# A change to a kernel

A Trainium2 kernel in raw Bass. Each change is traced through the code before it is run; then its result is given, and at the end why.

## The inputs

From the reference program:

~~~python
kernel_name = 'mk_vit_tower_d1_tok_img512_r4_a38f97'
~~~

The reference program's inputs, by name, type and shape:

~~~text
x: float32 [128, 64, 64, 3]
L0_tok_conv_w: float32 [16, 16, 15, 128]
L0_tok_conv_b: float32 [128]
L0_tok_gamma: float32 [128]
L0_tok_beta: float32 [128]
L0_tok_dense_w: float32 [128, 128]
L0_tok_dense_b: float32 [128]
L0_attn_wq: float32 [128, 128]
L0_attn_bq: float32 [128]
L0_attn_wk: float32 [128, 128]
L0_attn_bk: float32 [128]
L0_attn_wv: float32 [128, 128]
L0_attn_bv: float32 [128]
L0_attn_wg: float32 [128, 128]
L0_attn_bg: float32 [128]
L0_ffn_gate_w: float32 [64, 128]
L0_ffn_w1: float32 [64, 128, 64]
L0_ffn_w3: float32 [64, 128, 64]
L0_ffn_w2: float32 [64, 64, 128]
L0_ffn_sw1: float32 [128, 128]
L0_ffn_sw3: float32 [128, 128]
L0_ffn_sw2: float32 [128, 128]
~~~

## The kernel

This version passes the check below. Parts that the changes do not touch are left out, as marked.

~~~python
from contextlib import ExitStack
import numpy as np
import concourse.bass as bass
from concourse import mybir
F32 = mybir.dt.float32
BF16 = mybir.dt.bfloat16
I32 = mybir.dt.int32
U32 = mybir.dt.uint32
ALU = mybir.AluOpType
ACT = mybir.ActivationFunctionType
AX = mybir.AxisListType
P = 128
IMAGES, SIDE, CH = 128, 64, 3
PATCH = 16
GRID = SIDE // PATCH
T = GRID * GRID
TOKENS = IMAGES * T
NT = TOKENS // P
TG = 4
NG = NT // TG
GN = TG * P
TS = 2
NS = NT // TS
LATE = 5
GB = IMAGES // NG
KP = PATCH * PATCH * CH
NCH = KP // P
EDGE = PATCH * CH
HEADS = 8
HD = P // HEADS
QM = 4
NE = 64
TOPK = 2
CAP = 256
HID = 64
BLK = 128
EG = 4
NEG = NE // EG
NOV = 32
BIG = 1 << 20
LN_TOK, LN = 1e-3, 1e-5
ROUTE_SCALE = 2.5
ROWS = NE * CAP + NOV * BLK
assert (TOKENS * TOPK) // (BLK + 1) < NOV
def constants():
    ident = np.eye(P, dtype=np.float32)
    center = ident - np.float32(1.0 / P)
    gam = (1.0 - 2.0 ** (-5.0 - np.arange(HEADS, dtype=np.float32))).astype(np.float32)
    j, i = np.arange(P)[:, None], np.arange(P)[None, :]
    keep = (j // T == i // T) & (j >= i)
    decay = np.zeros((P, HEADS, P), np.float32)
# ... lines 52 to 54 left out
    before = (j < i).astype(np.float32)
# ... lines 56 to 60 left out
NC_CONST = 3 * P + 2 * NE + QM + HEADS * P
def tower(nc, xp, xe, wp, we, sq, w13, w2, vecs, rows, cst, out):
    ctx = ExitStack()
    with ctx:
        def sb(name, shape, dt=F32):
            return ctx.enter_context(nc.sbuf_tensor(name, shape, dt))
        def sem(name):
            return ctx.enter_context(nc.semaphore(name))
        buf = nc.dram_tensor("expert_rows", (ROWS, P), F32, kind="Internal").ap()
        C = sb("C", [P, NC_CONST])
# ... lines 71 to 75 left out
        head = C[:, 3 * P + 2 * NE:3 * P + 2 * NE + QM]
        decay = C[:, 3 * P + 2 * NE + QM:NC_CONST]
        V = sb("V", [P, 5])
        conv_b, gamma, beta, bq, bk = (V[:, n:n + 1] for n in range(5))
        R = sb("R", [P, 3 * P])
        vg_bias, dense_bias = R[:, 0:2 * P], R[:, 2 * P:3 * P]
        SQ = sb("SQ", [P, 8 * P + NE])
        dw, wq, wk, wvg, s1, s3, s2, gw = (SQ[:, a:b] for a, b in (
            (0, P), (P, 2 * P), (2 * P, 3 * P), (3 * P, 5 * P), (5 * P, 6 * P), (6 * P, 7 * P),
            (7 * P, 8 * P), (8 * P, 8 * P + NE)))
        WP = sb("WP", [P, 2, 5, NCH // 2, P])
        W = sb("W", [P, NCH, P])
        WE = sb("WE", [2 * EDGE, 2, P])
        gdw = sb("gdw", [P, P])
        WD = sb("WD", [P, P])
        betab = sb("betab", [P, P])
        cvec = sb("cvec", [P, P])
        bqm = sb("bqm", [P, QM])
        before = sb("before", [P, P], BF16)
        ones = sb("ones", [P, P], BF16)
        mhalf = sb("mhalf", [P, 1])
        FILLR = 16
        fill = sb("fill", [P, FILLR, P])
        XR = 8
        X = sb("X", [P, 2, NCH, GN])
        XE = sb("XE", [2 * EDGE, 2, 2, GN])
# ... lines 102 to 110 left out
        qm = sb("qm", [P, 2, QM, P])
        kT = sb("kT", [P, 2, 2, P])
        vg = sb("vg", [P, 4, 2 * P])
        ST = sb("ST", [P, 2, HEADS, P])
# ... lines 115 to 122 left out
        OH = sb("OH", [P, 4, TOPK, NE], BF16)
# ... lines 124 to 131 left out
        NW = 6
        NY = 4
# ... lines 134 to 138 left out
        hT = sb("hT", [P, 2, EG, BLK])
        ys = sb("ys", [P, NY, EG, P])
        shg = sb("shg", [P, TS * P])
        shT = sb("shT", [P, TS, P])
        ovv = sb("ovv", [P, NE])
        ovw = sb("ovw", [P, NE])
        ovl = sb("ovl", [P, NOV])
        ovf = sb("ovf", [P, NOV])
        ovrow = sb("ovrow", [P, NOV], I32)
        ovexp = sb("ovexp", [P, NOV], I32)
        ovm = sb("ovm", [P, NOV])
        ova = sb("ova", [P, NOV])
        ovc = sb("ovc", [P, 8])
        ovs = sb("ovs", [P, 1])
        ovn = sb("ovn", [P, 1], I32)
        pr = X[:, :, :, :].rearrange("p a c n -> p (a c n)")[:, 0:NT * TOPK * P].rearrange(
            "p (t k d) -> p t k d", t=NT, k=TOPK)
        bank = [ctx.enter_context(nc.psum_tensor(f"bank{n}", [P, 512], F32)) for n in range(8)]
        CONV, A, TR, QK, VG, S0, S1, O = bank
        XT = A, S1
        GU = bank[2:4]
        Y = bank[4:6]
        SH1, SH3 = CONV[:, 0:TS * P], CONV[:, TS * P:2 * TS * P]
        c_in, v_in, r_in, sq_in, we_in = sem("c_in"), sem("v_in"), sem("r_in"), sem("sq_in"), sem("we_in")
        wp_in = [sem("wp_in0"), sem("wp_in1")]
        x_in = [[sem(f"x_in{n}_{part}") for part in range(3)] for n in range(2)]
        filled_tile, filled, pr_zeroed = sem("filled_tile"), sem("filled"), sem("pr_zeroed")
        spare_filled = sem("spare_filled")
        ones_set, kT_zeroed = sem("ones_set"), sem("kT_zeroed")
        w_ready, wd_in_ready, wd_ps, wd_ready, cvec_ready, bqm_ready, before_ready = (sem(n) for n in (
            "w_ready", "wd_in_ready", "wd_ps", "wd_ready", "cvec_ready", "bqm_ready", "before_ready"))
        conv_ps, yT_ready = sem("conv_ps"), sem("yT_ready")
        y_ps, ystat, r1_ready, h_ready, hstat, r2_ready = (sem(n) for n in (
            "y_ps", "ystat", "r1_ready", "h_ready", "hstat", "r2_ready"))
        xn_ready, xnT_ps, xnT_ready = sem("xn_ready"), sem("xnT_ps"), sem("xnT_ready")
        qk_ps, vg_ps, qk_ready, vg_ready, g_ready = (sem(n) for n in (
            "qk_ps", "vg_ps", "qk_ready", "vg_ready", "g_ready"))
        s_ps, st_ready, av_ps, av_read, h2stat, r3_ready, h2_ready = (sem(n) for n in (
            "s_ps", "st_ready", "av_ps", "av_read", "h2stat", "r3_ready", "h2_ready"))
        xf_ready, x2T_ps, x2T_ready, lg_ps, th_ready, oh_ready = (sem(n) for n in (
            "xf_ready", "x2T_ps", "x2T_ready", "lg_ps", "th_ready", "oh_ready"))
        acc_ready, pos_ps, pos_read, slot_ready = (sem(n) for n in (
            "acc_ready", "pos_ps", "pos_read", "slot_ready"))
        sent = [sem(f"sent{n}") for n in range(XR)]
        dve_step, pool_step = sem("dve_step"), sem("pool_step")
        count_ps, list_ready = sem("count_ps"), sem("list_ready")
        xb_in = [sem(f"xb_in{n}") for n in range(NW + 1)]
        ew_in = [sem(f"ew_in{n}") for n in range(NW + 1)]
        xbT_ps, xbT_ready, gu_ps, gs_ready, hT_ready, ey_ps, ys_ready = (sem(n) for n in (
            "xbT_ps", "xbT_ready", "gu_ps", "gs_ready", "hT_ready", "ey_ps", "ys_ready"))
        put = [sem(f"put{n}") for n in range(NY)]
        sh_ps, shg_ready, shT_ready, so_ps, so_ready = (sem(n) for n in (
            "sh_ps", "shg_ready", "shT_ready", "so_ps", "so_ready"))
        pr_in = [sem(f"pr_in{n}") for n in range(NS)]
        fin_ready, stored = sem("fin_ready"), sem("stored")
        block = ctx.enter_context(nc.Block())
        NB = NEG + 1
        OVER = NEG - NY
        def group(i):
            return i if i < OVER else i - 1
        def loaded(i):
            return (NW, EG) if i == OVER else (group(i) % NW, group(i) // NW + 1)
        def run_before(g):
            return g + 1 if g < OVER else g + 2
        def stores(i):
            return sum(EG if j == OVER else 1 for j in range(i % NY, min(i, NB), NY))
        MORE = NOV // EG - 1
        LAST = NT + 5
        SHARED = [TG * (NG - 1) - 1 + p for p in range(LATE)]
        assert all(i >= TS * p + TS + 3 for p, i in enumerate(SHARED)) and SHARED[-1] + 1 < LAST
        FILLS = NE * CAP // P // FILLR
        SPARES = NOV * BLK // P // FILLR
        assert FILLS * FILLR * P == NE * CAP and SPARES * FILLR * P == NOV * BLK
        def first_blocks(g):
            return buf[g * EG * CAP:(g + 1) * EG * CAP].rearrange("(e s) w -> s e w", e=EG)[0:BLK]
        @block.sync
        def _(sp):
            HC = NCH // 2
            def load_group(g):
                if g >= 2:
                    sp.wait_ge(conv_ps, g - 1)
                for n in range(2):
                    if g == 0:
                        sp.dma_start(WP[:, n], wp[n]).then_inc(wp_in[n], 16)
                    sp.dma_start(X[:, g % 2, n * HC:(n + 1) * HC], xp[g, :, n * HC:(n + 1) * HC]
                                 ).then_inc(x_in[g % 2][n], 16)
                sp.dma_start(XE[:, g % 2], xe[g]).then_inc(x_in[g % 2][2], 16)
            load_group(0)
            sp.dma_start(WE[:, :, :], we.rearrange("(c k) d -> k c d", k=2 * EDGE)).then_inc(we_in, 16)
            sp.dma_start(V[:, :], vecs).then_inc(v_in, 16)
            sp.dma_start(SQ[:, :], sq).then_inc(sq_in, 16)
            sp.dma_start(C[:, :], cst).then_inc(c_in, 16)
            sp.dma_start(R[:, :], rows.partition_broadcast(P)).then_inc(r_in, 16)
            load_group(1)
            sp.wait_ge(filled_tile, 1)
            main = buf[0:NE * CAP].rearrange("(p r) w -> p r w", p=P)
            spare = buf[NE * CAP:].rearrange("(p r) w -> p r w", p=P)
            for n in range(FILLS):
                if n == 3:
                    load_group(2)
                sp.dma_start(main[:, n * FILLR:(n + 1) * FILLR], fill[:, :, :]).then_inc(filled, 16)
            load_group(3)
            for n in range(SPARES):
                sp.dma_start(spare[:, n * FILLR:(n + 1) * FILLR], fill[:, :, :]).then_inc(spare_filled, 16)
            def load_weights(g):
                if g >= NW:
                    sp.wait_ge(ey_ps, run_before(g - NW))
                sp.dma_start(w13s[:, g % NW], w13[g * EG:(g + 1) * EG].rearrange("e d n -> d e n")
                             ).then_inc(ew_in[g % NW], 16)
                sp.dma_start(w2s[HID:P, g % NW], w2[g * EG:(g + 1) * EG].rearrange("e d n -> d e n")
                             ).then_inc(ew_in[g % NW], 16)
            def load_rows(g):
                if g >= NW:
                    sp.wait_ge(xbT_ps, run_before(g - NW))
                sp.dma_start(xb[:, g % NW], first_blocks(g)).then_inc(xb_in[g % NW], 16)
            def load_overflow(n, e):
                row = sp.value_load(ovrow[0:1, bass.ds(n * EG + e, 1)], min_val=0,
                                    max_val=NE * CAP + (NOV - 1) * BLK)
                sp.dma_start(xb[:, NW, e], buf[bass.ds(row, BLK), :]).then_inc(xb_in[NW], 16)
                exp = sp.value_load(ovexp[0:1, bass.ds(n * EG + e, 1)], min_val=0, max_val=NE - 1)
                sp.dma_start(w13s[:, NW, e],
                             w13[bass.ds(exp, 1)].rearrange("e d n -> (e d) n")).then_inc(ew_in[NW], 16)
                sp.dma_start(w2s[HID:P, NW, e],
                             w2[bass.ds(exp, 1)].rearrange("e d n -> (e d) n")).then_inc(ew_in[NW], 16)
            for q in range(NW):
                load_weights(q)
            for n in range(XR):
                sp.wait_ge(sent[n], 16 * TOPK * (NT // XR))
            for q in range(NW):
                load_rows(q)
            sp.wait_ge(list_ready, 1)
            sp.wait_ge(spare_filled, 16 * SPARES)
            for g in range(NW, NEG):
                if (g - NW) % 2 == 0 and (g - NW) // 2 < EG:
                    load_overflow(0, (g - NW) // 2)
                load_weights(g)
                load_rows(g)
            more = sp.value_load(ovn[0:1, 0:1], min_val=0, max_val=NOV // EG - 1)
            for n in range(MORE):
                with sp.If(more > n):
                    sp.wait_ge(ey_ps, NB + n)
                    for e in range(EG):
                        load_overflow(n + 1, e)
            ov = out.rearrange("(t p) d -> p t d", p=P)
            for p in range(NS):
                sp.wait_ge(fin_ready, p + 1)
                sp.dma_start(ov[:, p * TS:(p + 1) * TS], h[:, p * TS:(p + 1) * TS]).then_inc(stored, 16)
            sp.wait_ge(stored, 16 * NS)
        @block.tensor
        def _(pe):
            HC = NCH // 2
            def conv(g, j):
                if j % HC == 0:
                    pe.wait_ge(x_in[g % 2][j // HC], 16 * (g // 2 + 1))
                    if g == 0 and j < NCH:
                        pe.wait_ge(w_ready, j // HC + 1)
                    if g == 0 and j == NCH:
                        pe.wait_ge(we_in, 16)
                if j == 0 and g >= 1:
                    pe.wait_ge(yT_ready, g)
                if j < NCH:
                    w, x = W[:, j], X[:, g % 2, j]
                else:
                    w, x = WE[:, j - NCH], XE[:, g % 2, j - NCH]
                mm = nc.tensor.matmul(CONV[:, :], w, x, start=(j == 0), stop=(j == NCH + 1))
                if j == NCH + 1:
                    mm.then_inc(conv_ps, 1)
            def embed(t):
                pe.wait_ge(yT_ready, t // TG + 1)
                if t >= 1:
                    pe.wait_ge(h_ready, t)
                y = yT[:, t // TG % 2, t % TG * P:(t % TG + 1) * P]
                nc.tensor.transpose(A[:, 0:P], y, ident)
                nc.tensor.matmul(A[:, P:2 * P], y, WD[:, :], start=True, stop=True).then_inc(y_ps, 1)
            def turn_xn(t):
                pe.wait_ge(xn_ready, t + 1)
                if t >= 4:
                    pe.wait_ge(x2T_ready, t - 3)
                nc.tensor.transpose(TR[:, 0:P], xn[:, t % 2], ident).then_inc(xnT_ps, 1)
            def project(t):
                pe.wait_ge(xnT_ready, t + 1)
                if t >= 1:
                    pe.wait_ge(qk_ready, t)
                nc.tensor.matmul(QK[:, 0:P], wq, xnT[:, t % 2], start=True, stop=True)
                nc.tensor.matmul(QK[:, P:2 * P], wk, xnT[:, t % 2], start=True, stop=True).then_inc(qk_ps, 1)
                if t >= 1:
                    pe.wait_ge(vg_ready, t)
                nc.tensor.matmul(VG[:, 0:2 * P], xnT[:, t % 2], wvg, start=True, stop=True).then_inc(vg_ps, 1)
            def scores(t):
                pe.wait_ge(qk_ready, t + 1)
                if t >= 1:
                    pe.wait_ge(st_ready, 2 * t)
                for n, s in enumerate((S0, S1)):
                    mm = nc.tensor.matmul(s[:, :], kT[:, t % 2, n], qm[:, t % 2].rearrange("p a i -> p (a i)"),
                                          start=True, stop=True)
                mm.then_inc(s_ps, 1)
            def attend(t, n):
                if n == 0:
                    pe.wait_ge(vg_ready, t + 1)
                    if t >= 2:
                        pe.wait_ge(th_ready, t - 1)
                pe.wait_ge(st_ready, 2 * t + n + 1)
                for hh in range(n * QM, (n + 1) * QM):
                    mm = nc.tensor.matmul(O[:, hh * HD:(hh + 1) * HD], ST[:, t % 2, hh],
                                          vg[:, t % 4, hh * HD:(hh + 1) * HD], start=True, stop=True)
                if n == 1:
                    mm.then_inc(av_ps, 1)
            def places(t):
                pe.wait_ge(oh_ready, t + 1)
# ... lines 348 to 350 left out
                if t >= 1:
                    pe.wait_ge(acc_ready, t)
                pe.wait_ge(av_read, min(t + 3, NT))
                pe.wait_ge(th_ready, t + 1)
                for k in range(TOPK):
                    mm = nc.tensor.matmul(O[:, 0:NE], before[:, :], OH[:, t % 4, k],
                                          start=(k == 0), stop=(t == 0 and k == TOPK - 1))
                if t >= 1:
                    mm = nc.tensor.matmul(O[:, 0:NE], ones[:, :], acc[:, t % 3], start=False, stop=True)
                mm.then_inc(pos_ps, 1)
            def turn_xf(t):
                pe.wait_ge(xf_ready, t + 1)
                pe.wait_ge(xnT_ready, min(t + 4, NT))
                nc.tensor.transpose(TR[:, 0:P], xrow[:, t % XR], ident).then_inc(x2T_ps, 1)
            def logits(t):
                pe.wait_ge(x2T_ready, t + 1)
                if t >= 1:
                    pe.wait_ge(pos_read, t)
                pe.wait_ge(av_read, min(t + 2, NT))
                nc.tensor.matmul(O[:, 0:NE], x2T[:, t], gw, start=True, stop=True).then_inc(lg_ps, 1)
            def shared_up(p):
                pe.wait_ge(x2T_ready, TS * (p + 1))
                if p == 0:
                    pe.wait_ge(yT_ready, NG)
                else:
                    pe.wait_ge(so_ready, p)
                x = x2T[:, p * TS:(p + 1) * TS].rearrange("p t n -> p (t n)")
                nc.tensor.matmul(SH1, s1, x, start=True, stop=True)
                nc.tensor.matmul(SH3, s3, x, start=True, stop=True).then_inc(sh_ps, 1)
            def shared_down(p):
                pe.wait_ge(shT_ready, p + 1)
                for n in range(TS):
                    mm = nc.tensor.matmul(SH1[:, n * P:(n + 1) * P], shT[:, n], s2, start=True, stop=True)
                mm.then_inc(so_ps, 1)
            for j in range(NCH + 2):
                conv(0, j)
            pe.wait_ge(c_in, 16)
            pe.wait_ge(sq_in, 16)
            pe.wait_ge(wd_in_ready, 1)
            nc.tensor.matmul(QK[:, 0:P], center, gdw[:, :], start=True, stop=True)
            nc.tensor.matmul(VG[:, 0:P], betab[:, :], dw, start=True, stop=True).then_inc(wd_ps, 1)
            pe.wait_ge(wd_ready, 1)
            pe.wait_ge(cvec_ready, 1)
            def conv_step(i, n):
                g, j = (i + 1) // TG + 1, 2 * ((i + 1) % TG) + n
                if i == 0:
                    conv(g, n)
                if g < NG:
                    conv(g, j)
            embed(0)
            for i in range(LAST):
                if 0 <= i - 2 < NT:
                    scores(i - 2)
                if 0 <= i - 4 < NT:
                    turn_xf(i - 4)
                if 0 <= i - 3 < NT:
                    attend(i - 3, 0)
                if i - 1 in SHARED:
                    shared_down(SHARED.index(i - 1))
                if 0 <= i - 1 < NT:
                    project(i - 1)
                if 0 <= i - 3 < NT:
                    attend(i - 3, 1)
                conv_step(i, 0)
                if i in SHARED:
                    shared_up(SHARED.index(i))
# ... lines 417 to 426 left out
            pe.wait_ge(pos_read, NT)
            nc.tensor.matmul(O[:, 0:NE], ones[:, :], acc[:, NT % 3], start=True, stop=True).then_inc(count_ps, 1)
            def turn_rows(q, u, v=0, first=False, back=2):
                if not first:
                    pe.wait_ge(xbT_ready, q - back + 1)
                for e in range(EG):
                    mm = nc.tensor.transpose(XT[u][:, e * BLK:(e + 1) * BLK], xb[:, v, e], ident)
                mm.then_inc(xbT_ps, 1)
            def gate_up(q, u, v=0, first=False, back=2):
                if not first:
                    pe.wait_ge(hT_ready, q - back + 1)
                pe.wait_ge(xbT_ready, q + 1)
                for e in range(EG):
                    mm = nc.tensor.matmul(GU[u][:, e * BLK:(e + 1) * BLK], w13s[:, v, e], xbT[:, u, e],
                                          start=True, stop=True)
                mm.then_inc(gu_ps, 1)
            def down(q, u, v=0, first=False, back=2):
                if not first:
                    pe.wait_ge(ys_ready, q - back + 1)
                pe.wait_ge(hT_ready, q + 1)
                for e in range(EG):
                    mm = nc.tensor.matmul(Y[u][:, e * P:(e + 1) * P], hT[HID:P, u, e], w2s[HID:P, v, e],
                                          start=True, stop=True)
                mm.then_inc(ey_ps, 1)
            for i in range(NB + 2):
                if i < NB:
# ... lines 453 to 474 left out
        def _(act):
            def evac_y(g):
                act.wait_ge(conv_ps, g + 1)
                if g == 0:
                    act.wait_ge(v_in, 16)
                if g >= 2:
                    act.wait_ge(y_ps, TG * (g - 1))
                nc.scalar.activation(yT[:, g % 2].rearrange("d (b p) -> d b p", p=T),
                                     CONV[:, :].rearrange("d (p b) -> d b p", p=T),
                                     ACT.Identity, bias=conv_b).then_inc(yT_ready, 1)
            def evac_xn(t):
                act.wait_ge(xnT_ps, t + 1)
                if t >= 2:
                    act.wait_ge(vg_ps, t - 1)
                nc.scalar.activation(xnT[:, t % 2], TR[:, 0:P], ACT.Copy).then_inc(xnT_ready, 1)
            def evac_qk(t):
# ... lines 491 to 494 left out
                if t >= 2:
                    act.wait_ge(s_ps, t - 1)
                for m in range(QM):
                    nc.scalar.activation(qm[:, t % 2, m], QK[:, 0:P], ACT.Identity,
                                         bias=bqm[:, m:m + 1], scale=head[:, m:m + 1])
                for n in range(2):
                    own = slice(n * P // 2, (n + 1) * P // 2)
                    ins = nc.scalar.activation(kT[own, t % 2, n], QK[own, P:2 * P], ACT.Identity, bias=bk[own])
                ins.then_inc(qk_ready, 1)
            def gates(t):
                act.wait_ge(vg_ready, t + 1)
                nc.scalar.activation(vg[:, t % 4, P:2 * P], vg[:, t % 4, P:2 * P], ACT.Silu).then_inc(g_ready, 1)
            def evac_xf(t):
                act.wait_ge(x2T_ps, t + 1)
                nc.scalar.activation(x2T[:, t], TR[:, 0:P], ACT.Copy).then_inc(x2T_ready, 1)
            def tanhs(t):
                act.wait_ge(lg_ps, t + 1)
                if t >= 2:
                    act.wait_ge(oh_ready, t - 1)
                nc.scalar.activation(th[:, t % 2], O[:, 0:NE], ACT.Tanh, scale=0.5).then_inc(th_ready, 1)
            def shared_gate(p):
                act.wait_ge(sh_ps, p + 1)
                if p >= 1:
                    act.wait_ge(shT_ready, p)
                nc.scalar.activation(shg[:, :], SH1, ACT.Silu).then_inc(shg_ready, 1)
# ... lines 520 to 536 left out
            def evac_rows(q, u, v=0, first=False, back=2):
                act.wait_ge(xbT_ps, q + 1)
                if not first:
                    act.wait_ge(gu_ps, q - back + 1)
                nc.scalar.activation(xbT[:, u].rearrange("p e s -> p (e s)"), XT[u][:, :], ACT.Copy
                                     ).then_inc(xbT_ready, 1)
            def gate(q, u, v=0, first=False, back=2):
                act.wait_ge(gu_ps, q + 1)
                if not first:
                    act.wait_ge(hT_ready, q - back + 1)
                nc.scalar.activation(gs[HID:P, u], GU[u][0:HID, :], ACT.Silu).then_inc(gs_ready, 1)
            for i in range(NB + 1):
                if i < NB:
                    evac_rows(i, i % 2, first=i < 2)
                if 0 <= i - 1 < NB:
                    gate(i - 1, (i - 1) % 2, first=i - 1 < 2)
            for p in range(LATE, NS):
                shared_gate(p)
            more = act.value_load(ovn[0:1, 0:1], min_val=0, max_val=NOV // EG - 1)
            for n in range(MORE):
                with act.If(more > n):
                    evac_rows(n + NB, 0, back=1)
                    gate(n + NB, 0, back=1)
        @block.vector
        def _(dve):
            steps = [0]
            def own(ins):
                steps[0] += 1
                ins.then_inc(dve_step, 1)
                dve.wait_ge(dve_step, steps[0])
            HC = NCH // 2
            for n in range(2):
                dve.wait_ge(wp_in[n], 16)
                c = slice(n * HC, (n + 1) * HC)
                own(nc.vector.tensor_tensor(W[:, c], WP[:, n, 0], WP[:, n, 1], ALU.add))
                for s in range(2, 5):
                    ins = nc.vector.tensor_tensor(W[:, c], W[:, c], WP[:, n, s], ALU.add)
                    if s == 4:
                        ins.then_inc(w_ready, 1)
                    else:
                        own(ins)
            dve.wait_ge(v_in, 16)
            dve.wait_ge(sq_in, 16)
            nc.vector.tensor_scalar(gdw[:, :], dw, gamma, None, ALU.mult)
            nc.vector.tensor_copy(betab[:, :], beta.to_broadcast([P, P])).then_inc(wd_in_ready, 1)
            dve.wait_ge(c_in, 16)
            nc.vector.tensor_copy(before[:, :], before_f).then_inc(before_ready, 1)
            nc.vector.tensor_scalar(bqm[:, :], head, bq, None, ALU.mult).then_inc(bqm_ready, 1)
            dve.wait_ge(r_in, 16)
            dve.wait_ge(wd_ps, 1)
            nc.vector.tensor_tensor(cvec[:, :], VG[:, 0:P], dense_bias, ALU.add).then_inc(cvec_ready, 1)
            def step(ins):
                steps[0] += 1
                ins.then_inc(dve_step, 1)
                return steps[0]
# ... lines 592 to 636 left out
            def middle_steps(i):
                a, f = 0 <= i - 3 < NT, 0 <= i - 5 < NT
                t, u = i - 3, i - 5
                if a:
                    dve.wait_ge(av_ps, t + 1)
                    dve.wait_ge(g_ready, t + 1)
                    nc.vector.tensor_tensor(go[:, :], O[:, 0:P], vg[:, t % 4, P:2 * P], ALU.mult
                                            ).then_inc(av_read, 1)
                if a:
                    dve.wait_ge(av_read, t + 1)
                    nc.vector.tensor_tensor(h[:, t], h[:, t], go[:, :], ALU.add).then_inc(h2_ready, 1)
                if f:
# ... lines 649 to 670 left out
            def bias_vg(t):
                dve.wait_ge(vg_ps, t + 1)
                if t >= 4:
                    dve.wait_ge(av_ps, t - 3)
                nc.vector.tensor_tensor(vg[:, t % 4], VG[:, 0:2 * P], vg_bias, ALU.add).then_inc(vg_ready, 1)
            def norm_h(t):
                dve.wait_ge(r2_ready, t + 1)
                if t >= 2:
                    dve.wait_ge(xnT_ps, t - 1)
                nc.vector.tensor_scalar(xn[:, t % 2], h[:, t], mv2[:, t % 2, 0:1], rs2[:, t % 2],
                                        ALU.subtract, ALU.mult).then_inc(xn_ready, 1)
            def norm_h2(t):
                dve.wait_ge(r3_ready, t + 1)
                if t >= XR:
                    dve.wait_ge(sent[t % XR], 16 * TOPK * (t // XR))
                    dve.wait_ge(x2T_ps, t - XR + 1)
                nc.vector.tensor_scalar(xrow[:, t % XR], h[:, t], mv3[:, t % 2, 0:1], rs3[:, t % 2],
                                        ALU.subtract, ALU.mult).then_inc(xf_ready, 1)
            def decay_scores(t):
                dve.wait_ge(s_ps, t + 1)
                if t >= 2:
                    dve.wait_ge(av_ps, t - 1)
                for n, s in enumerate((S0, S1)):
                    nc.vector.tensor_tensor(
                        ST[:, t % 2, n * QM:(n + 1) * QM].rearrange("p a i -> p (a i)"), s[:, :],
                        decay[:, n * 512:(n + 1) * 512], ALU.mult).then_inc(st_ready, 1)
            def shared_hidden(p):
                dve.wait_ge(shg_ready, p + 1)
                if p >= 1:
                    dve.wait_ge(so_ps, p)
                nc.vector.tensor_tensor(shT[:, :].rearrange("p t n -> p (t n)"), SH3, shg[:, :],
                                        ALU.mult).then_inc(shT_ready, 1)
            def shared_add(p):
                dve.wait_ge(so_ps, p + 1)
                hp = h[:, p * TS:(p + 1) * TS].rearrange("p t n -> p (t n)")
                nc.vector.tensor_tensor(hp, SH1, hp, ALU.add).then_inc(so_ready, 1)
# ... lines 707 to 730 left out
            nc.vector.tensor_scalar(ovm[:, :], ovl[:, :], 0.5, None, ALU.is_gt)
            own(nc.vector.tensor_scalar(ova[:, :], expert[:, 0:NOV], -1.0, -float(BLK), ALU.add, ALU.mult))
            own(nc.vector.tensor_tensor(ovm[:, :], ovm[:, :], ova[:, :], ALU.mult))
            own(nc.vector.scalar_tensor_tensor(out=ovm[:, :], in0=expert[:, 0:NOV], scalar=float(BLK),
                                               in1=ovm[:, :], op0=ALU.mult, op1=ALU.add))
            nc.vector.scalar_tensor_tensor(out=ovrow[:, :], in0=ovf[:, :], scalar=float(CAP),
                                           in1=ovm[:, :], op0=ALU.mult, op1=ALU.add)
            nc.vector.tensor_scalar(ovexp[:, :], ovf[:, :], float(NE - 1), None, ALU.min)
            own(nc.vector.tensor_scalar(ovc[:, :], ovl[:, ::EG], 0.5, None, ALU.is_gt))
            own(nc.vector.tensor_reduce(ovs[:, :], ovc[:, 1:], AX.X, ALU.add))
            nc.vector.tensor_copy(ovn[:, :], ovs[:, :]).then_inc(list_ready, 1)
            def hidden(q, u, v=0, first=False, back=2):
                dve.wait_ge(gs_ready, q + 1)
                if not first:
                    dve.wait_ge(ey_ps, q - back + 1)
                nc.vector.tensor_tensor(hT[HID:P, u].rearrange("p e s -> p (e s)"), GU[u][HID:P, :],
                                        gs[HID:P, u], ALU.mult).then_inc(hT_ready, 1)
            def evac_out(q, u):
                dve.wait_ge(ey_ps, q + 1)
                z = q % NY if q < NB else 0
                if q >= NB:
                    dve.wait_ge(put[0], 16 * (stores(NY * NB) + (q - NB) * EG))
                elif q >= NY:
                    dve.wait_ge(put[z], 16 * stores(q))
                nc.vector.tensor_copy(ys[:, z].rearrange("p e n -> p (e n)"), Y[u][:, :]).then_inc(ys_ready, 1)
            for i in range(NB + 2):
                if 0 <= i - 1 < NB:
                    hidden(i - 1, (i - 1) % 2, first=i - 1 < 2)
                if 0 <= i - 2 < NB:
                    evac_out(i - 2, (i - 2) % 2)
            for p in range(LATE, NS):
                shared_hidden(p)
                shared_add(p)
            more = dve.value_load(ovn[0:1, 0:1], min_val=0, max_val=NOV // EG - 1)
            for n in range(MORE):
                with dve.If(more > n):
                    hidden(n + NB, 0, back=1)
                    evac_out(n + NB, 0)
            for p in range(NS):
                dve.wait_ge(pr_in[p], 16 * TOPK * TS)
# ... lines 771 to 781 left out
        def _(pool):
            steps = [0]
            def own(ins):
                steps[0] += 1
                ins.then_inc(pool_step, 1)
                pool.wait_ge(pool_step, steps[0])
            pool.memset(kT[:, :, :, :], 0.0).then_inc(kT_zeroed, 1)
            pool.memset(fill[:, :, :], 0.0).then_inc(filled_tile, 1)
            pool.memset(mhalf[:, :], -0.5)
# ... lines 791 to 793 left out
            def rstd(t, stat, eps, mv, ve, rs, ready):
                pool.wait_ge(stat, t + 1)
                own(pool.tensor_scalar(ve[:, t % 2], mv[:, t % 2, 1:2], 1.0, eps, ALU.mult, ALU.add))
                pool.tensor_tensor(rs[:, t % 2], ve[:, t % 2], mhalf[:, :], ALU.pow).then_inc(ready, 1)
            def accumulate(t):
                pool.wait_ge(oh_ready, t + 1)
                if t >= 2:
                    pool.wait_ge(pos_ps, t - 1)
                own(pool.tensor_tensor(acc[:, (t + 1) % 3], acc[:, t % 3], OH[:, t % 4, 0], ALU.add))
                pool.tensor_tensor(acc[:, (t + 1) % 3], acc[:, (t + 1) % 3], OH[:, t % 4, 1], ALU.add
                                   ).then_inc(acc_ready, 1)
                pool.wait_ge(acc_ready, t + 1)
            def send(t, k):
                pool.wait_ge(slot_ready, t + 1)
                pool.wait_ge(xf_ready, t + 1)
                if t == 0:
                    pool.wait_ge(filled, 16 * FILLS)
                pool.indirect_dma_start(
                    buf, bass.IndirectOffsetOnAxis(ap=slots[:, k, t:t + 1], axis=0),
                    xrow[:, t % XR], None, bounds_check=NE * CAP - 1, oob_is_err=False
                ).then_inc(sent[t % XR], 16)
            for i in range(LAST):
# ... lines 816 to 822 left out
                    rstd(i, hstat, LN, mv2, ve2, rs2, r2_ready)
                if 0 <= i - 6 < NT:
                    send(i - 6, 1)
                if 0 <= i - 3 < NT:
                    rstd(i - 3, h2stat, LN, mv3, ve3, rs3, r3_ready)
            for k in range(TOPK):
                send(NT - 1, k)
            pool.wait_ge(conv_ps, NG)
            pool.memset(pr[:, :, :, :], 0.0).then_inc(pr_zeroed, 1)
            def store_rows(q, z):
                pool.wait_ge(ys_ready, q + 1)
                if q < NB and q != OVER:
                    pool.dma_start(first_blocks(group(q)), ys[:, z]).then_inc(put[z], 16)
                else:
                    n = 0 if q == OVER else q - NB + 1
                    for e in range(EG):
                        row = pool.value_load(ovrow[0:1, bass.ds(n * EG + e, 1)], min_val=0,
                                              max_val=NE * CAP + (NOV - 1) * BLK)
                        pool.dma_start(buf[bass.ds(row, BLK), :], ys[:, z, e]).then_inc(put[z], 16)
            for q in range(NB):
                store_rows(q, q % NY)
            more = pool.value_load(ovn[0:1, 0:1], min_val=0, max_val=NOV // EG - 1)
            for n in range(MORE):
                with pool.If(more > n):
                    store_rows(n + NB, 0)
                    pool.wait_ge(put[0], 16 * (stores(NY * NB) + (n + 1) * EG))
            for z in range(NY):
                pool.wait_ge(put[z], 16 * stores(NY * NB + z))
            pool.wait_ge(pr_zeroed, 1)
            for t in range(NT):
                for k in range(TOPK):
                    pool.indirect_dma_start(
                        pr[:, t, k], None, buf,
                        bass.IndirectOffsetOnAxis(ap=slots[:, k, t:t + 1], axis=0),
                        bounds_check=NE * CAP - 1, oob_is_err=False).then_inc(pr_in[t // TS], 16)
def kernel(x, L0_tok_conv_w, L0_tok_conv_b, L0_tok_gamma, L0_tok_beta, L0_tok_dense_w, L0_tok_dense_b,
           L0_attn_wq, L0_attn_bq, L0_attn_wk, L0_attn_bk, L0_attn_wv, L0_attn_bv, L0_attn_wg, L0_attn_bg,
# ... lines 860 to 862 left out
    x = np.asarray(x)
    img = x.reshape(NG, GB, GRID, PATCH, GRID, PATCH, CH).transpose(0, 3, 5, 6, 2, 4, 1)
    xp = np.ascontiguousarray(img).reshape(NG, NCH, P, GN).transpose(0, 2, 1, 3)
    xe = np.zeros((NG, 4, EDGE, GRID, GRID, GB), x.dtype)
    xe[:, 0, :, 1:] = img[:, PATCH - 1].reshape(NG, EDGE, GRID, GRID, GB)[:, :, :-1]
    xe[:, 1, :, :-1] = img[:, 0].reshape(NG, EDGE, GRID, GRID, GB)[:, :, 1:]
    xe[:, 2, :, :, 1:] = img[:, :, PATCH - 1].reshape(NG, EDGE, GRID, GRID, GB)[:, :, :, :-1]
    xe[:, 3, :, :, :-1] = img[:, :, 0].reshape(NG, EDGE, GRID, GRID, GB)[:, :, :, 1:]
    xe = xe.reshape(NG, 2, 2 * EDGE, GN).transpose(0, 2, 1, 3)
    cw = np.asarray(L0_tok_conv_w).reshape(PATCH, PATCH, 5, CH, P)
    wp = np.zeros((5, PATCH, PATCH, CH, P), cw.dtype)
    wp[0] = cw[:, :, 0]
    wp[1, :, :-1] = cw[:, 1:, 1]
    wp[2, :, 1:] = cw[:, :-1, 2]
    wp[3, :-1] = cw[1:, :, 3]
    wp[4, 1:] = cw[:-1, :, 4]
    wp = wp.reshape(5, 2, NCH // 2, P, P).transpose(1, 3, 0, 2, 4)
    we = np.concatenate([cw[0, :, 3].reshape(EDGE, P), cw[PATCH - 1, :, 4].reshape(EDGE, P),
                         cw[:, 0, 1].reshape(EDGE, P), cw[:, PATCH - 1, 2].reshape(EDGE, P)])
    sq = np.concatenate([np.asarray(L0_tok_dense_w), np.asarray(L0_attn_wq).T, np.asarray(L0_attn_wk).T,
                         np.asarray(L0_attn_wv).T, np.asarray(L0_attn_wg).T, np.asarray(L0_ffn_sw1),
                         np.asarray(L0_ffn_sw3), np.asarray(L0_ffn_sw2), np.asarray(L0_ffn_gate_w).T], 1)
    w13 = np.concatenate([np.asarray(L0_ffn_w1), np.asarray(L0_ffn_w3)], 2)
    vecs = np.stack([np.asarray(v) for v in (L0_tok_conv_b, L0_tok_gamma, L0_tok_beta, L0_attn_bq, L0_attn_bk)], 1)
    rows = np.concatenate([np.asarray(L0_attn_bv), np.asarray(L0_attn_bg), np.asarray(L0_tok_dense_b)])
    cst = constants()
    nc = bacc.Bacc("TRN2", target_bir_lowering=False, num_devices=1)
    arrays, args = {}, []
    for name, a in (("xp", xp), ("xe", xe), ("wp", wp), ("we", we), ("sq", sq), ("w13", w13),
                    ("w2", np.asarray(L0_ffn_w2)), ("vecs", vecs), ("rows", rows), ("cst", cst)):
        a = np.ascontiguousarray(a)
        arrays[name] = a
        args.append(nc.dram_tensor(name, a.shape, mybir.dt.from_np(a.dtype), kind="ExternalInput").ap())
    res = nc.dram_tensor("out", (TOKENS, P), F32, kind="ExternalOutput").ap()
    tower(nc, *args, res)
    r = run_bass_kernel_spmd(nc, [arrays], core_ids=[0])
    return np.asarray(r.results[0]["out"]).reshape(IMAGES, T, P)
~~~

## The check

Each version is built for the chip and then run in the instruction-level simulator with its race detector on. The run must end, and the outputs must be finite and agree with the reference within bounds. A version can fail by a data race, a semaphore race, a deadlock, NaN or inf, wrong values, a read of memory that it has not written, or a refusal by the build. The simulator fills memory that was never written with NaN and refuses most reads of bytes that still belong to an earlier tile.

## Change 1, to the kernel above

~~~diff
--- before.py
+++ after.py
@@ -21,10 +21,12 @@
 GN = TG * P
 TS = 2
 NS = NT // TS
-LATE = 5
+LATE = 1
 GB = IMAGES // NG
 KP = PATCH * PATCH * CH
 NCH = KP // P
+NL = 3
+HC = NCH // NL
 EDGE = PATCH * CH
 HEADS = 8
 HD = P // HEADS
@@ -83,7 +85,7 @@
         dw, wq, wk, wvg, s1, s3, s2, gw = (SQ[:, a:b] for a, b in (
             (0, P), (P, 2 * P), (2 * P, 3 * P), (3 * P, 5 * P), (5 * P, 6 * P), (6 * P, 7 * P),
             (7 * P, 8 * P), (8 * P, 8 * P + NE)))
-        WP = sb("WP", [P, 2, 5, NCH // 2, P])
+        WP = sb("WP", [P, NL, 5, HC, P])
         W = sb("W", [P, NCH, P])
         WE = sb("WE", [2 * EDGE, 2, P])
         gdw = sb("gdw", [P, P])
@@ -159,9 +161,10 @@
         GU = bank[2:4]
         Y = bank[4:6]
         SH1, SH3 = CONV[:, 0:TS * P], CONV[:, TS * P:2 * TS * P]
-        c_in, v_in, r_in, sq_in, we_in = sem("c_in"), sem("v_in"), sem("r_in"), sem("sq_in"), sem("we_in")
-        wp_in = [sem("wp_in0"), sem("wp_in1")]
-        x_in = [[sem(f"x_in{n}_{part}") for part in range(3)] for n in range(2)]
+        c_in, decay_in, v_in, r_in, sq_in, we_in = (sem(n) for n in (
+            "c_in", "decay_in", "v_in", "r_in", "sq_in", "we_in"))
+        wp_in = [sem(f"wp_in{n}") for n in range(NL)]
+        x_in = [[sem(f"x_in{n}_{part}") for part in range(NL + 1)] for n in range(2)]
         filled_tile, filled, pr_zeroed = sem("filled_tile"), sem("filled"), sem("pr_zeroed")
         spare_filled = sem("spare_filled")
         ones_set, kT_zeroed = sem("ones_set"), sem("kT_zeroed")
@@ -186,7 +189,7 @@
         ew_in = [sem(f"ew_in{n}") for n in range(NW + 1)]
         xbT_ps, xbT_ready, gu_ps, gs_ready, hT_ready, ey_ps, ys_ready = (sem(n) for n in (
             "xbT_ps", "xbT_ready", "gu_ps", "gs_ready", "hT_ready", "ey_ps", "ys_ready"))
-        put = [sem(f"put{n}") for n in range(NY)]
+        put, put_over = [sem(f"put{n}") for n in range(NY)], sem("put_over")
         sh_ps, shg_ready, shT_ready, so_ps, so_ready = (sem(n) for n in (
             "sh_ps", "shg_ready", "shT_ready", "so_ps", "so_ready"))
         pr_in = [sem(f"pr_in{n}") for n in range(NS)]
@@ -201,7 +204,7 @@
         def run_before(g):
             return g + 1 if g < OVER else g + 2
         def stores(i):
-            return sum(EG if j == OVER else 1 for j in range(i % NY, min(i, NB), NY))
+            return sum(j != OVER for j in range(i % NY, min(i, NB), NY))
         MORE = NOV // EG - 1
         LAST = NT + 5
         SHARED = [TG * (NG - 1) - 1 + p for p in range(LATE)]
@@ -213,23 +216,23 @@
             return buf[g * EG * CAP:(g + 1) * EG * CAP].rearrange("(e s) w -> s e w", e=EG)[0:BLK]
         @block.sync
         def _(sp):
-            HC = NCH // 2
             def load_group(g):
                 if g >= 2:
                     sp.wait_ge(conv_ps, g - 1)
-                for n in range(2):
+                for n in range(NL):
                     if g == 0:
                         sp.dma_start(WP[:, n], wp[n]).then_inc(wp_in[n], 16)
                     sp.dma_start(X[:, g % 2, n * HC:(n + 1) * HC], xp[g, :, n * HC:(n + 1) * HC]
                                  ).then_inc(x_in[g % 2][n], 16)
-                sp.dma_start(XE[:, g % 2], xe[g]).then_inc(x_in[g % 2][2], 16)
+                sp.dma_start(XE[:, g % 2], xe[g]).then_inc(x_in[g % 2][NL], 16)
             load_group(0)
             sp.dma_start(WE[:, :, :], we.rearrange("(c k) d -> k c d", k=2 * EDGE)).then_inc(we_in, 16)
             sp.dma_start(V[:, :], vecs).then_inc(v_in, 16)
             sp.dma_start(SQ[:, :], sq).then_inc(sq_in, 16)
-            sp.dma_start(C[:, :], cst).then_inc(c_in, 16)
+            sp.dma_start(C[:, 0:NC_CONST - HEADS * P], cst[:, 0:NC_CONST - HEADS * P]).then_inc(c_in, 16)
             sp.dma_start(R[:, :], rows.partition_broadcast(P)).then_inc(r_in, 16)
             load_group(1)
+            sp.dma_start(decay, cst[:, NC_CONST - HEADS * P:]).then_inc(decay_in, 16)
             sp.wait_ge(filled_tile, 1)
             main = buf[0:NE * CAP].rearrange("(p r) w -> p r w", p=P)
             spare = buf[NE * CAP:].rearrange("(p r) w -> p r w", p=P)
@@ -260,6 +263,13 @@
                              w13[bass.ds(exp, 1)].rearrange("e d n -> (e d) n")).then_inc(ew_in[NW], 16)
                 sp.dma_start(w2s[HID:P, NW, e],
                              w2[bass.ds(exp, 1)].rearrange("e d n -> (e d) n")).then_inc(ew_in[NW], 16)
+            def store_overflow(n, q):
+                z = q % NY if q < NB else 0
+                sp.wait_ge(ys_ready, q + 1)
+                for e in range(EG):
+                    row = sp.value_load(ovrow[0:1, bass.ds(n * EG + e, 1)], min_val=0,
+                                        max_val=NE * CAP + (NOV - 1) * BLK)
+                    sp.dma_start(buf[bass.ds(row, BLK), :], ys[:, z, e]).then_inc(put_over, 16)
             for q in range(NW):
                 load_weights(q)
             for n in range(XR):
@@ -273,12 +283,14 @@
                     load_overflow(0, (g - NW) // 2)
                 load_weights(g)
                 load_rows(g)
+            store_overflow(0, OVER)
             more = sp.value_load(ovn[0:1, 0:1], min_val=0, max_val=NOV // EG - 1)
             for n in range(MORE):
                 with sp.If(more > n):
                     sp.wait_ge(ey_ps, NB + n)
                     for e in range(EG):
                         load_overflow(n + 1, e)
+                    store_overflow(n + 1, NB + n)
             ov = out.rearrange("(t p) d -> p t d", p=P)
             for p in range(NS):
                 sp.wait_ge(fin_ready, p + 1)
@@ -286,7 +298,6 @@
             sp.wait_ge(stored, 16 * NS)
         @block.tensor
         def _(pe):
-            HC = NCH // 2
             def conv(g, j):
                 if j % HC == 0:
                     pe.wait_ge(x_in[g % 2][j // HC], 16 * (g // 2 + 1))
@@ -324,14 +335,15 @@
                 if t >= 1:
                     pe.wait_ge(vg_ready, t)
                 nc.tensor.matmul(VG[:, 0:2 * P], xnT[:, t % 2], wvg, start=True, stop=True).then_inc(vg_ps, 1)
-            def scores(t):
-                pe.wait_ge(qk_ready, t + 1)
-                if t >= 1:
-                    pe.wait_ge(st_ready, 2 * t)
-                for n, s in enumerate((S0, S1)):
-                    mm = nc.tensor.matmul(s[:, :], kT[:, t % 2, n], qm[:, t % 2].rearrange("p a i -> p (a i)"),
-                                          start=True, stop=True)
-                mm.then_inc(s_ps, 1)
+            def scores(t, n):
+                if n == 0:
+                    pe.wait_ge(qk_ready, t + 1)
+                    if t >= 1:
+                        pe.wait_ge(st_ready, 2 * t)
+                mm = nc.tensor.matmul((S0, S1)[n][:, :], kT[:, t % 2, n], qm[:, t % 2].rearrange("p a i -> p (a i)"),
+                                      start=True, stop=True)
+                if n == 1:
+                    mm.then_inc(s_ps, 1)
             def attend(t, n):
                 if n == 0:
                     pe.wait_ge(vg_ready, t + 1)
@@ -400,11 +412,13 @@
             embed(0)
             for i in range(LAST):
                 if 0 <= i - 2 < NT:
-                    scores(i - 2)
+                    scores(i - 2, 0)
+                if 0 <= i - 3 < NT:
+                    attend(i - 3, 0)
+                if 0 <= i - 2 < NT:
+                    scores(i - 2, 1)
                 if 0 <= i - 4 < NT:
                     turn_xf(i - 4)
-                if 0 <= i - 3 < NT:
-                    attend(i - 3, 0)
                 if i - 1 in SHARED:
                     shared_down(SHARED.index(i - 1))
                 if 0 <= i - 1 < NT:
@@ -564,8 +578,7 @@
                 steps[0] += 1
                 ins.then_inc(dve_step, 1)
                 dve.wait_ge(dve_step, steps[0])
-            HC = NCH // 2
-            for n in range(2):
+            for n in range(NL):
                 dve.wait_ge(wp_in[n], 16)
                 c = slice(n * HC, (n + 1) * HC)
                 own(nc.vector.tensor_tensor(W[:, c], WP[:, n, 0], WP[:, n, 1], ALU.add))
@@ -688,6 +701,8 @@
                                         ALU.subtract, ALU.mult).then_inc(xf_ready, 1)
             def decay_scores(t):
                 dve.wait_ge(s_ps, t + 1)
+                if t == 0:
+                    dve.wait_ge(decay_in, 16)
                 if t >= 2:
                     dve.wait_ge(av_ps, t - 1)
                 for n, s in enumerate((S0, S1)):
@@ -748,10 +763,10 @@
             def evac_out(q, u):
                 dve.wait_ge(ey_ps, q + 1)
                 z = q % NY if q < NB else 0
-                if q >= NB:
-                    dve.wait_ge(put[0], 16 * (stores(NY * NB) + (q - NB) * EG))
-                elif q >= NY:
-                    dve.wait_ge(put[z], 16 * stores(q))
+                if q >= NY:
+                    dve.wait_ge(put[z], 16 * (stores(q) if q < NB else stores(NY * NB)))
+                if q >= NB or q == OVER + NY:
+                    dve.wait_ge(put_over, 16 * EG * max(q - NB + 1, 1))
                 nc.vector.tensor_copy(ys[:, z].rearrange("p e n -> p (e n)"), Y[u][:, :]).then_inc(ys_ready, 1)
             for i in range(NB + 2):
                 if 0 <= i - 1 < NB:
@@ -829,23 +844,15 @@
                 send(NT - 1, k)
             pool.wait_ge(conv_ps, NG)
             pool.memset(pr[:, :, :, :], 0.0).then_inc(pr_zeroed, 1)
-            def store_rows(q, z):
-                pool.wait_ge(ys_ready, q + 1)
-                if q < NB and q != OVER:
-                    pool.dma_start(first_blocks(group(q)), ys[:, z]).then_inc(put[z], 16)
-                else:
-                    n = 0 if q == OVER else q - NB + 1
-                    for e in range(EG):
-                        row = pool.value_load(ovrow[0:1, bass.ds(n * EG + e, 1)], min_val=0,
-                                              max_val=NE * CAP + (NOV - 1) * BLK)
-                        pool.dma_start(buf[bass.ds(row, BLK), :], ys[:, z, e]).then_inc(put[z], 16)
             for q in range(NB):
-                store_rows(q, q % NY)
+                if q != OVER:
+                    pool.wait_ge(ys_ready, q + 1)
+                    pool.dma_start(first_blocks(group(q)), ys[:, q % NY]).then_inc(put[q % NY], 16)
             more = pool.value_load(ovn[0:1, 0:1], min_val=0, max_val=NOV // EG - 1)
             for n in range(MORE):
                 with pool.If(more > n):
-                    store_rows(n + NB, 0)
-                    pool.wait_ge(put[0], 16 * (stores(NY * NB) + (n + 1) * EG))
+                    pool.wait_ge(put_over, 16 * EG * (n + 2))
+            pool.wait_ge(put_over, 16 * EG)
             for z in range(NY):
                 pool.wait_ge(put[z], 16 * stores(NY * NB + z))
             pool.wait_ge(pr_zeroed, 1)
@@ -876,7 +883,7 @@
     wp[2, :, 1:] = cw[:, :-1, 2]
     wp[3, :-1] = cw[1:, :, 3]
     wp[4, 1:] = cw[:-1, :, 4]
-    wp = wp.reshape(5, 2, NCH // 2, P, P).transpose(1, 3, 0, 2, 4)
+    wp = wp.reshape(5, NL, HC, P, P).transpose(1, 3, 0, 2, 4)
     we = np.concatenate([cw[0, :, 3].reshape(EDGE, P), cw[PATCH - 1, :, 4].reshape(EDGE, P),
                          cw[:, 0, 1].reshape(EDGE, P), cw[:, PATCH - 1, 2].reshape(EDGE, P)])
     sq = np.concatenate([np.asarray(L0_tok_dense_w), np.asarray(L0_attn_wq).T, np.asarray(L0_attn_wk).T,
~~~

### Trace

1. The diff in order.
 - `LATE` 5 to 1; new `NL = 3`, `HC = NCH // NL` = 2.
 - `WP` becomes `[P, NL, 5, HC, P]`.
 - Semaphores: new `decay_in` and `put_over`, three `wp_in`, four parts per `x_in` set.
 - `stores(i)` skips `OVER`.
 - `load_group` moves thirds; the `C` load is split into a low part (`c_in`) and `decay` (`decay_in`).
 - `store_overflow` on SP writes `buf` from `ys`.
 - `scores` is split in halves around `attend(i - 3, 0)`; `turn_xf` moves after both.
 - DVE loops over `NL`; `decay_scores(0)` waits for `decay_in`; `evac_out` waits change.
 - Pool loses `store_rows` and waits on `put_over`.
 - Host `wp` is reshaped with `NL`, `HC`.

2. Constants: NT = 16, NG = 4, NS = 8, NCH = 6, EG = 4, NEG = 16, NB = 17, NY = 4, OVER = 12. `WP` holds 3·5·2·128 = 3840 floats per partition, as did 2·5·3·128, so SBUF does not grow. The printed semaphores number 111 before and 116 after, below the 256 on the core, of which some are reserved.

3. Weights. Host `wp.reshape(5, 3, 2, P, P).transpose(1, 3, 0, 2, 4)` gives (3, P, 5, 2, P), and `wp[n]` matches `WP[:, n]`. DVE writes `W[:, 0:2]`, `[2:4]`, `[4:6]`, each last add incrementing `w_ready` to 1, 2, 3. Each trip's chained adds are still separated by `own`.

4. Convolution waits. Is every chunk covered? For g = 0, `j % HC == 0` at 0, 2, 4, 6 selects `x_in` parts 0, 1, 2, 3; part 3 is `x_in[...][NL]` for `XE`. `w_ready` is asked for 1, 2, 3, and j = 6 adds `we_in`. For g = 1, `conv_step(0, 0)` issues j = 0 then 2, and `conv_step(0, 1)` issues 1 then 3. Chunk 1 follows part 0's wait and chunk 3 follows part 1's. At i = 1 and 2 the pairs are (4, 5) and (6, 7), each headed by its wait. The last group g = 3 runs at i = 7 to 10, ending on j = 7. All chunks are covered, and `start` still comes first.

5. Constants split. `decay` begins at `3 * P + 2 * NE + QM`, which equals NC_CONST − HEADS·P. The first DMA ends there and the second starts there. `head` ends exactly at the cut. The printed reader of `decay` is `decay_scores`, whose t = 0 call waits for 16; later calls follow it on DVE. The DMA sits before the `filled_tile` wait, so nothing blocks it. The exact slices of `ident`, `center`, `before_f` and `expert` are in omitted lines and the layout of `constants` is partly omitted; the size term 3P + 2NE leaves them below `head`.

6. Scores split. Can S1 be written while DVE still reads it? `scores(t, 0)` waits `st_ready >= 2 * t`, covering both halves of tile t−1, before either matmul. `s_ps` is attached to half 1, and the tensor-engine page says matmuls complete in program order, so it covers half 0 also. `kT` and `qm` reuse waits on `s_ps` and stays covered.

7. Does the earlier `attend(i - 3, 0)` form a cycle? Middle trip i = 8: `attend(5, 0)` needs `vg_ready` 6, `st_ready` 11 and `th_ready` 4. `scores(6, 0)` already required `st_ready` 12. `project(6)`, issued in trip 7, already required `vg_ready` 6. `th_ready` 4 is the tanh of tile 3. `logits(3)` needs `av_read` 5, hence attend(4) from trip 7; attend(5) needs its tanh, so `logits(3)` must be issued in trip 7's tail. It needs only `turn_xf(3)`, also trip 7. One possibility remains: ACT could place `evac_xf(4)` ahead of `tanhs(3)`, and `turn_xf(4)` now comes after attend(5, 0). ACT's loop order is omitted, so that stays unproved. Nothing printed closes such a cycle.

8. Bank O. `attend(t, 0)` overwrites what tanh read, and `th_ready` covers that. DVE's read of the places result is covered because `logits` waited for `pos_read`. The move alters neither.

9. `LATE = 1`. SHARED = [11]; 11 ≥ 5 and 12 < 21 satisfy the assert. Conv ended at trip 10, and `shared_up(0)` waits `yT_ready` 4, so CONV is free. ACT and DVE then run p = 1 to 7 late. Each `shared_up(p)` waits `so_ready` p; the late PE loop is omitted. DVE keeps hidden then add per p, so `SH1` and `SH3` hand over as before. Adding into `h` later only moves it further behind `norm_h2`.

10. `ys` reuse after the store moved to SP. Slot 0 serves q = 0, 4, 8, 12, 16. `stores(12)` = 3, so evac_out(12) asks put[0] ≥ 48. At q = 16, `stores(16)` is still 3 because 12 is skipped; `q == OVER + NY` adds put_over ≥ 64, all four SP stores. At q = 17, put[0] ≥ 64 covers q = 16's store, and put_over ≥ 64 holds. At q = 18, put_over ≥ 128 covers q = 17. At the last, q = 23, it asks 448 = seven groups. Other slots: z = 1 ends at stores = 4, and Pool issues q = 1, 5, 9, 13.

11. Can groups on `put_over` mix? Group q = 17 is issued after `ys_ready` 18, whose evacuation waited for 64. Group q = 18 likewise follows 128. Each wait asks for a full group sum, which is the DMA page's rule that only the full increment means landed data.

12. Does SP hang? Before `store_overflow(0, 12)`, SP's last load g = 15 waits `ey_ps` run_before(9) = 10, needing nothing from `put_over`. It then waits `ys_ready` 13, supplied by DVE from put[0] on Pool. Only q = 16 needs the SP stores. In an overflow round n = 0, SP waits `ey_ps` 17, loads, then waits `ys_ready` 18; DVE needs put_over 64 and put[0] 64, both already issued. The If conditions match across queues.

13. Removed Pool waits. Pool skips `ys_ready` 13 but asks 14 next. Gathers follow put_over ≥ 64, or 64·(n+2) per taken round, plus all `put[z]`. The final put[0] ≥ 64 equals q = 0, 4, 8, 16. SP reads `ovrow` after `list_ready`, and `ovn` likewise. Pool's `ovn` read follows `ys_ready` 17.

14. DRAM hazards. Used overflow rows are f·256 + 128 and unused ones 16384 + 128·idx, disjoint from `first_blocks`. Spare fills were waited by SP, main fills were waited before sends, and loads of the same rows precede `ys_ready`. Source and destination are both F32, so SP's hardware descriptor path, which cannot cast, is legal.

15. Weighing: no fault follows from printed lines. The riskiest new access is evac_out(16) overwriting `ys` slot 0 while SP stores from it; `dve.wait_ge(put_over, 16 * EG * max(q - NB + 1, 1))` closes it. The residual risk is a cycle through the omitted ACT order with the later `turn_xf`. A pass is forecast.

Verdict before the run: it passes the check (chance of passing: 85 in 100).

### Result

The version failed with a data race.

~~~text
PsumBankConflict: PSUM bank conflict (core 0): PE WRITE(bank7) and the earlier DVE READ(bank7) both use PSUM bank 7, partitions 0-31, and nothing orders them: the earlier instruction is DVE instruction #49 and engine PE is only synchronized with DVE instructions through #47.
Prior Instruction I-3627 : DVE TensorTensor wait:S[g_ready]>=1 out=[dt.float32@go_set:[[128, 128], [1, 128]]] in=[dt.float32@bank7_set:[[512, 128], [1, 128]], dt.float32@vg_set+128:[[1024, 128], [1, 128]]] op=AluOpType.mult  update:S[av_read]++1
Current Instruction I-1849 :  PE Matmult wait:S[st_ready]>=3 out=[dt.float32@bank7_set:[[512, 128], [1, 16]]] in=[dt.float32@vg_set+256:[[1024, 128], [1, 16]], dt.float32@ST_set+1024:[[2048, 128], [1, 128]]] start_tensor_calc=True stop_tensor_calc=True tile_size=(128, 128) tile_position=(0, 0) 
~~~

## Trying a fix

PE writes `bank7` (`O`) in `attend(1, 0)`: `st_ready` >= 3 is 2·1+0+1. The unordered read is DVE #49, the `go` multiply of tile 0 (`g_ready` >= 1, increments `av_read` to 1). PE knows DVE only through #47, although `scores(2, 0)` asked `st_ready` 4. `attend` asks `th_ready` only for t >= 2, where `logits(t - 2)` had waited `av_read` t. For t = 1 the cover was `turn_xf(0)`, whose `xf_ready` 1 follows the tile-0 read; the change moved `attend(i - 3, 0)` ahead of it. A repair must make `attend(t, 0)` wait until tile t−1's product was read, `av_read` >= t. Placed in `attend`, it keeps the new order. The other writers of `O`, `places` and `logits`, already wait `av_read` themselves.

~~~diff
--- before.py
+++ after.py
@@ -348,4 +348,6 @@
                 if n == 0:
                     pe.wait_ge(vg_ready, t + 1)
+                    if t >= 1:
+                        pe.wait_ge(av_read, t)
                     if t >= 2:
                         pe.wait_ge(th_ready, t - 1)
~~~

`attend(1, 0)` now follows the increment carried by DVE #49; for t >= 2 the wait is already implied by `th_ready`. The new risk is a cycle, since `scores(2, 1)` now sits behind `av_read` 1. At most one DVE instruction lies between #47 and #49, too few for both multiplies of `decay_scores(2)`, so the read comes before them. Only waits are added. A second fault in the left-out loops or the overflow stores remains possible. Chance of passing: 88 in 100.

The patched version passed the check.

The run confirms that the added `pe.wait_ge(av_read, t)` cures the race and that no hidden fault stops this check; the patched version was not run on a chip. For t >= 2 the wait is redundant, and no part of the change is given up. "The other writers of `O`, `places` and `logits`" omits the count matmul, covered by `pos_read`. That `xf_ready` 1 follows the read rests partly on left-out DVE lines, so it is only likely.

## Why change 1 failed

The rule is the Trainium skill's on PSUM: accesses by two engines to one bank and quadrant must be ordered, whatever columns they touch. Before the change the order was likely carried by `turn_xf(0)`, through `norm_h2(0)`, which normalises the `h` that the product is added into. A chip would be harmed when the two meet: a collision with wrong reads, or tile 0's result overwritten before it is read.

The trace in hindsight. Step 8 went wrong: "Bank O. `attend(t, 0)` overwrites what tanh read, and `th_ready` covers that." It took tanh and the places result as the bank's only readers and left out `go`'s read of `O[:, 0:P]`. It also ignored the guard `if t >= 2`. "The move alters neither" therefore missed the order that the displaced `turn_xf(0)` had supplied.

Step 7 examined the moved call only as a possible deadlock and only at i = 8, where `logits(3)` supplies `av_read` 5. Running i = 4 would have shown `attend(1, 0)` with no printed wait reaching `av_read` 1. Its "It needs only `turn_xf(3)`" also left out `pos_read` 3, which `logits(3)` waits for; that slip did not decide the result. The bodies of `attend`, `turn_xf` and `scores`, their places in the loop and the `go` read are printed. The tail of each PE trip and the DVE steps that raise `h2stat` are not, but the message confirms that nothing there orders the pair.

Step 15 then named the `ys` reuse as riskiest and a cycle as the residual risk; the fault was neither. The recounts in steps 2, 4, 10 and 11 hold.

To carry over. When a call is moved ahead of another on the same queue, list the waits of the call it now precedes, and check every other engine's access to the memory that the moved call reads or writes, the first trips included, where guards such as `if t >= 2` drop a wait.
